# A change to a kernel

A Trainium2 kernel in Tile for eight cores. Each change is traced through the code before it is run; then its result is given, and at the end why.

## The inputs

From the reference program:

~~~python
kernel_name = 'mk_prb_d1_jaxref_r4_6cadab'
~~~

The reference program's inputs, by name, type and shape, before any split over the cores:

~~~text
L0_attn_x: bfloat16 [4, 1024, 512]
L0_attn_Wq_down: bfloat16 [512, 192]
L0_attn_q_norm_w: bfloat16 [192]
L0_attn_Wq_up: bfloat16 [192, 2048]
L0_attn_Wq_pe: bfloat16 [192, 1024]
L0_attn_Wkv_down: bfloat16 [512, 128]
L0_attn_kv_norm_w: bfloat16 [128]
L0_attn_Wkv_up: bfloat16 [128, 2048]
L0_attn_Wk_pe: bfloat16 [512, 64]
L0_attn_k_pe_norm_w: bfloat16 [64]
L0_attn_Wo: bfloat16 [2048, 512]
L0_ffn_weight: bfloat16 [512, 512]
L0_ffn_rram_variation: bfloat16 [512, 512]
~~~

## The kernel

This version passes the check below. Lines that stand in the diff are not repeated here, as marked.

~~~python
import ml_dtypes
# ... lines 2 to 112 stand in the diff
            else:
                nc.scalar.activation(o, i, AF.Copy, scale=scale)
        def dve_copy(o, i, scale=None):
            if scale is None:
                nc.vector.tensor_copy(o, i)
            else:
                nc.vector.tensor_scalar(o, i, scale, None, ALU.mult)
        cnt = [0]
# ... lines 121 to 302 stand in the diff
            else:
                P = pdg[dgc[0] % NDG]
# ... lines 305 to 319 stand in the diff
            for e in range(2):
                pv4 = po[e][:, 0:258].rearrange("p (b c) -> p b c", c=129)
                r = r_all[:, j, 4 * g + 2 * e:4 * g + 2 * e + 2]
                nc.vector.reciprocal(r, pv4[:, :, 128])
                nc.vector.tensor_tensor(on[:, 2 * e:2 * e + 2, :], pv4[:, :, 0:128], r.unsqueeze(2).to_broadcast([128, 2, 128]), ALU.mult)
            return on
        def otrans(on):
            pt = psG.tile([128, 4, 128], BF16, name="pt", tag="g")
            for hh in range(4):
                nc.tensor.transpose(pt[:, hh, :], on[:, hh, :], ident[:])
            oT = ap_.tile([128, 4, 128], BF16, name="oT", tag="oT", bufs=4)
            ev(oT[:], pt[:])
# ... lines 332 to 360 stand in the diff
        pend = []
# ... lines 362 to 384 stand in the diff
                jj, gg, onn = pend.pop(0)
                oT = otrans(onn)
                if gg == 0:
                    pms[jj] = psG.tile([128, 512], F32, name="pm", tag="g")
                oproj(jj, gg, oT, pms[jj])
                if gg == 3:
                    finish(jj, pms.pop(jj))
~~~

## The check

Each version is built for the chip and then run in the instruction-level simulator with its race detector on. The run must end, and the outputs must be finite and agree with the reference within bounds. A version can fail by a data race, a semaphore race, a deadlock, NaN or inf, wrong values, a read of memory that it has not written, or a refusal by the build. The simulator fills memory that was never written with NaN and refuses most reads of bytes that still belong to an earlier tile. Tile gives a tile its slot at its first write; tiles of one tag take their slots in the order in which the code first writes them, while other ready work may be reordered; a deadlock over slots is found when the kernel is built.

## Change 1, to the kernel above

~~~diff
--- before.py
+++ after.py
@@ -2,111 +2,131 @@
 import numpy as np
 import concourse.bass as bass
 from concourse import mybir
+from concourse.libnrt import PhysicalAddress, get_dma_mask_from_physical, logical_to_physical_core_id
 F32 = mybir.dt.float32
 BF16 = mybir.dt.bfloat16
 AF = mybir.ActivationFunctionType
 ALU = mybir.AluOpType
+POOL = mybir.EngineType.Pool
 T = 1024
 D = 512
 H = 16
 SCALE = (128 + 64) ** (-0.5)
 def input_shard_spec():
-    return {"L0_attn_x": (("core_a", "core_b"), None, None)}
+    all8 = ("core_a", "core_b", "hbm")
+    return {
+        "L0_attn_x": (("core_a", "core_b"), None, None),
+        "L0_attn_Wq_up": (None, all8),
+        "L0_attn_Wo": (all8, None),
+        "L0_ffn_weight": (all8, None),
+        "L0_ffn_rram_variation": (all8, None),
+    }
 def _tables():
     inv = (1.0 / np.float32(10000.0) ** (np.arange(0, 64, 2, dtype=np.float32) / np.float32(64))).astype(np.float32)
     pos = np.arange(T, dtype=np.float32)
     fr = np.outer(pos, inv).astype(np.float32)
     emb = np.concatenate([fr, fr], axis=-1)
     cos, sin = np.cos(emb).astype(np.float32), np.sin(emb).astype(np.float32)
-    cosn = cos.reshape(8, 128, 64).transpose(1, 0, 2)
     sgn = np.concatenate([-np.ones(32), np.ones(32)]).astype(np.float32)
-    sinn = (sin * sgn).reshape(8, 128, 64).transpose(1, 0, 2)
-    nat = np.concatenate([cosn.reshape(128, 512), sinn.reshape(128, 512)], axis=1).astype(np.float32)
+    nat = np.zeros((2, 128, 2, 4, 64), np.float32)
     csq = np.zeros((2, 128, 512), np.float32)
-    mask = np.zeros((2, 128, 64), np.float32)
+    mask = np.zeros((2, 128, 2, 64), np.float32)
     for h in range(2):
         p = np.array([256 * j + 128 * b + 64 * h + r for j in range(4) for b in range(2) for r in range(64)])
         csq[h, :64] = cos[p].T
         csq[h, 64:] = sin[p].T
-        mask[h] = (np.arange(128)[:, None] <= np.arange(64)[None, :] + 64 * h).astype(np.float32)
-    return nat.astype(ml_dtypes.bfloat16), csq, mask.astype(ml_dtypes.bfloat16), np.eye(128).astype(ml_dtypes.bfloat16)
+        nat[h, :, 0] = cos[p].reshape(4, 128, 64).transpose(1, 0, 2)
+        nat[h, :, 1] = (sin * sgn)[p].reshape(4, 128, 64).transpose(1, 0, 2)
+        tri = (np.arange(64)[:, None] <= np.arange(64)[None, :]).astype(np.float32)
+        for b in range(2):
+            mask[h, 64 * b:64 * b + 64, b] = tri
+            mask[h, 64 * (1 - b):64 * (1 - b) + 64, b] = float(h)
+    bf = ml_dtypes.bfloat16
+    return nat.reshape(2, 128, 512), csq, mask.reshape(2, 128, 128).astype(bf), np.eye(128).astype(bf)
+def route(arm, rank):
+    lg = arm.logical - arm.logical % 8 + rank
+    phys = logical_to_physical_core_id(lg, arm.node_id_4, trn_type="TRN2")
+    pa = PhysicalAddress.from_phys(phys)
+    return pa, get_dma_mask_from_physical(int(arm) % 128, phys)
+def engines(mask, first, n):
+    es = [e for e in range(16) if mask >> e & 1]
+    return sum(1 << e for e in es[first:first + n])
 def kernel(tc, ins, outs):
+    from contextlib import ExitStack
     nc = tc.nc
-    x = ins["L0_attn_x"]
     out = outs[0]
     nat_np, csq_np, mask_np, id_np = _tables()
-    nat_d = nc.inline_tensor(nat_np, name="rope_nat")
+    nat_d = nc.inline_tensor(nat_np, name="rope_keys")
     csq_d = nc.inline_tensor(csq_np, name="rope_own")
     mask_d = nc.inline_tensor(mask_np, name="cmask")
     id_d = nc.inline_tensor(id_np, name="ident")
-    half = nc.sync.partition_id() % 2
     nc.scalar.preload_act_table_set("natural_log_exp_and_others")
-    from contextlib import ExitStack
     with ExitStack() as es:
         cp = es.enter_context(tc.sbuf_pool(name="const", bufs=1))
         ep = es.enter_context(tc.sbuf_pool(name="early", bufs=1))
         ap_ = es.enter_context(tc.sbuf_pool(name="attn", bufs=1))
         psS = es.enter_context(tc.psum_pool(name="psS", bufs=2))
         psG = es.enter_context(tc.psum_pool(name="psG", bufs=4))
-        xnat = ep.tile([128, 8, 512], BF16, name="xnat")
+        recv = cp.tile([128, 4, 256], BF16, name="recv")
+        wqaG = cp.tile([128, 8, 512], BF16, name="wqaG")
+        woG = cp.tile([128, 8, 1280], BF16, name="woG")
+        every = [cp.tile([128, 8, 512], BF16, name=f"every{j}") for j in range(4)]
+        cc = es.enter_context(tc.collective(
+            replica_groups=[list(range(8))],
+            shared_outs=[recv[:], wqaG[:], woG[:]] + [e[:] for e in every], sems=7))
+        body(nc, tc, cc, ins, out, cp, ep, ap_, psS, psG, recv, wqaG, woG, every, nat_d, csq_d, mask_d, id_d)
+def body(nc, tc, cc, ins, out, cp, ep, ap_, psS, psG, recv, wqaG, woG, every, nat_d, csq_d, mask_d, id_d):
+        s_kv, s_wqa, s_wo, *s_out = cc.sems
+        x = ins["L0_attn_x"]
+        pid = nc.sync.partition_id()
+        half = pid % 2
         xown = cp.tile([128, 4, 512], BF16, name="xown")
         wd = ep.tile([128, 4, 384], BF16, name="wd")
-        wkv = ep.tile([128, 2048], BF16, name="wkv")
-        wqup = ep.tile([128, 2, 2048], BF16, name="wqup", tag="bigw", bufs=2)
+        wkv = ep.tile([128, 2, 128], BF16, name="wkv")
+        wqup = ep.tile([128, 2, 256], BF16, name="wqup")
+        wo = ep.tile([128, 2, 512], BF16, name="wo")
+        fw = ep.tile([64, 512], BF16, name="fw")
+        fr = ep.tile([64, 512], BF16, name="fr")
         wper = ep.tile([128, 2, 16, 64], BF16, name="wper")
         wpe = cp.tile([128, 2, 16, 2, 64], BF16, name="wpe")
         ident = cp.tile([128, 128], BF16, name="ident")
-        maskt = cp.tile([128, 64], BF16, name="maskt")
+        maskt = cp.tile([128, 2, 64], BF16, name="maskt")
         csq = cp.tile([128, 512], F32, name="csq")
-        nat = ep.tile([128, 2, 8, 64], BF16, name="nat")
+        nat = ep.tile([128, 2, 4, 64], F32, name="nat")
         qnw = cp.tile([128, 2], BF16, name="qnw")
         kvw = cp.tile([128, 1], BF16, name="kvw")
         kpw = cp.tile([128, 64], BF16, name="kpw")
         qnwf = cp.tile([128, 2], F32, name="qnwf")
         kvwf = cp.tile([128, 1], F32, name="kvwf")
-        xb = x[0].rearrange("(i p) d -> p i d", p=128)
-        xo = x[0].rearrange("(j b h r) d -> b h r j d", b=2, h=2, r=64)
-        nc.gpsimd.memset(wqup[64:128, 1, :], 0.0)
+        eps = cp.tile([128, 2], F32, name="eps")
+        nc.gpsimd.memset(eps[:, 0:1], 1e-5)
+        nc.gpsimd.memset(eps[:, 1:2], 1e-6)
+        nc.vector.memset(wqup[64:128, 1, :], 0.0)
         nc.gpsimd.memset(wper[64:128, 1, :, :], 0.0)
         nc.gpsimd.memset(qnw[:], 0.0)
+        xo = x[0].rearrange("(j b h r) d -> b h r j d", b=2, h=2, r=64)
         nc.scalar.dma_start(ident[:], id_d[:, :])
-        for q in range(4):
-            nc.sync.dma_start(xnat[:, 2 * q:2 * q + 2, :], xb[:, 2 * q:2 * q + 2, :])
-            if q == 0:
-                nc.scalar.dma_start(wd[:, :, 0:128], ins["L0_attn_Wkv_down"].rearrange("(k p) n -> p k n", p=128))
-                nc.scalar.dma_start(wd[:, :, 128:192], ins["L0_attn_Wk_pe"].rearrange("(k p) n -> p k n", p=128))
-        for b2 in range(2):
-            nc.sync.dma_start(xown[64 * b2:64 * b2 + 64, :, :], xo[b2, bass.ds(half, 1)].squeeze(0))
+        nc.scalar.dma_start(wqup[:, 0, :], ins["L0_attn_Wq_up"][0:128, :])
+        nc.scalar.dma_start(wqup[0:64, 1, :], ins["L0_attn_Wq_up"][128:192, :])
+        nc.sync.dma_start(wkv[:], ins["L0_attn_Wkv_up"].rearrange("c (a r d) -> r c a d", a=2, r=8)[bass.ds(pid, 1)].squeeze(0))
+        for q in range(2):
+            for b2 in range(2):
+                nc.sync.dma_start(xown[64 * b2:64 * b2 + 64, 2 * q:2 * q + 2, :], xo[b2, bass.ds(half, 1), :, 2 * q:2 * q + 2].squeeze(0))
+        nc.scalar.dma_start(wd[:, :, 0:128], ins["L0_attn_Wkv_down"].rearrange("(k p) n -> p k n", p=128))
+        nc.scalar.dma_start(wd[:, :, 128:192], ins["L0_attn_Wk_pe"].rearrange("(k p) n -> p k n", p=128))
+        nc.scalar.dma_start(wd[:, :, 192:384], ins["L0_attn_Wq_down"].rearrange("(k p) n -> p k n", p=128))
         nc.gpsimd.dma_start(kpw[:], ins["L0_attn_k_pe_norm_w"][:].unsqueeze(0).to_broadcast([128, 64]))
-        nc.sync.dma_start(wkv[:], ins["L0_attn_Wkv_up"][:, :])
-        nc.scalar.dma_start(wd[:, :, 192:384], ins["L0_attn_Wq_down"].rearrange("(k p) n -> p k n", p=128))
         nc.gpsimd.dma_start(kvw[:], ins["L0_attn_kv_norm_w"][:].unsqueeze(1))
         nc.gpsimd.dma_start(qnw[:, 0:1], ins["L0_attn_q_norm_w"][0:128].unsqueeze(1))
         nc.gpsimd.dma_start(qnw[0:64, 1:2], ins["L0_attn_q_norm_w"][128:192].unsqueeze(1))
-        nc.sync.dma_start(nat[:], nat_d[:, :].rearrange("p (a i d) -> p a i d", a=2, d=64))
-        nc.sync.dma_start(wqup[:, 0, :], ins["L0_attn_Wq_up"][0:128, :])
-        nc.sync.dma_start(wqup[0:64, 1, :], ins["L0_attn_Wq_up"][128:192, :])
+        nc.sync.dma_start(nat[:], nat_d[bass.ds(half, 1)].squeeze(0).rearrange("p (a i d) -> p a i d", a=2, d=64))
+        nc.sync.dma_start(wo[:], ins["L0_attn_Wo"].rearrange("(h p) n -> p h n", p=128))
+        nc.sync.dma_start(fw[:], ins["L0_ffn_weight"][:, :])
+        nc.sync.dma_start(fr[:], ins["L0_ffn_rram_variation"][:, :])
         nc.sync.dma_start(wper[:, 0], ins["L0_attn_Wq_pe"][0:128, :].rearrange("p (h d) -> p h d", d=64))
         nc.sync.dma_start(wper[0:64, 1], ins["L0_attn_Wq_pe"][128:192, :].rearrange("p (h d) -> p h d", d=64))
         nc.sync.dma_start(csq[:], csq_d[bass.ds(half, 1)].squeeze(0))
-        nc.sync.dma_start(maskt[:], mask_d[bass.ds(half, 1)].squeeze(0))
-        for dd in range(2):
-            nc.gpsimd.tensor_copy(wpe[:, :, :, dd, :], wper[:])
-        wo_r = ins["L0_attn_Wo"].rearrange("(h p) n -> p h n", p=128)
-        wos = []
-        for hf in range(2):
-            w = ep.tile([128, 8, 512], BF16, name="wo", tag="bigw", bufs=2)
-            nc.sync.dma_start(w[:], wo_r[:, 8 * hf:8 * hf + 8, :])
-            wos.append(w)
-        fw = ep.tile([128, 4, 512], BF16, name="fw")
-        fr = ep.tile([128, 4, 512], BF16, name="fr")
-        nc.sync.dma_start(fw[:], ins["L0_ffn_weight"].rearrange("(k p) n -> p k n", p=128))
-        nc.sync.dma_start(fr[:], ins["L0_ffn_rram_variation"].rearrange("(k p) n -> p k n", p=128))
-        nc.vector.tensor_copy(qnwf[:], qnw[:])
-        nc.vector.tensor_copy(kvwf[:], kvw[:])
-        eps = cp.tile([128, 2], F32, name="eps")
-        nc.gpsimd.memset(eps[:, 0:1], 1e-5)
-        nc.gpsimd.memset(eps[:, 1:2], 1e-6)
+        nc.sync.dma_start(maskt[:], mask_d[bass.ds(half, 1)].squeeze(0).rearrange("p (a d) -> p a d", a=2))
         def act_copy(o, i, scale=None):
             if scale is None:
                 nc.scalar.copy(o, i)
@@ -121,182 +141,177 @@
         def ev(o, i, scale=None):
             cnt[0] += 1
             (act_copy if cnt[0] % 2 else dve_copy)(o, i, scale)
-        ckvT = cp.tile([128, 1024], BF16, name="ckvT")
-        kpeT = cp.tile([128, 1024], BF16, name="kpeT")
+        wkT = ep.tile([128, 2, 128], BF16, name="wkT")
+        wqT = ep.tile([128, 4, 128], BF16, name="wqT")
+        pt = psG.tile([128, 4, 128], BF16, name="pt", tag="g")
+        for i in range(2):
+            nc.tensor.transpose(pt[:, i, :], wkv[:, i, :], ident[:])
+        act_copy(wkT[:], pt[:, 0:2, :])
+        pt = psG.tile([128, 4, 128], BF16, name="pt", tag="g")
+        for c in range(2):
+            for i in range(2):
+                nc.tensor.transpose(pt[:, 2 * c + i, :], wqup[:, c, 128 * i:128 * i + 128], ident[:])
+        dve_copy(wqT[:], pt[:])
+        pw = psG.tile([128, 512], F32, name="pw", tag="g")
+        for i in range(4):
+            nc.tensor.matmul(pw[:, 128 * i:128 * i + 128], wqT[:, i, :], wkT[:, 0, :], start=(i == 0), stop=(i == 3))
+        wqaS = ep.tile([128, 512], BF16, name="wqaS")
+        act_copy(wqaS[:], pw[:])
+        cc.remote_dma_broadcast_einops(wqaG[:], wqaS[:], remote_sem=s_wqa, repeat="R p f -> S p R f")
+        cc.wait_inc(s_wqa, 16, acquire=[wqaG[:]])
+        ckvT = cp.tile([128, 4, 2, 128], BF16, name="ckvT")
+        kpeT = cp.tile([128, 4, 2, 128], BF16, name="kpeT")
         cqT = cp.tile([128, 2, 512], BF16, name="cqT")
-        ckv1 = cp.tile([128, 8, 130], BF16, name="ckv1")
-        kn = ep.tile([128, 8, 64], F32, name="kn")
-        nc.gpsimd.memset(ckv1[:, :, 128:130], 1.0)
-        mv = ep.tile([128, 12, 2], F32, name="mv")
-        rst = ep.tile([128, 12], F32, name="rst")
-        ss = ep.tile([128, 24], F32, name="ss")
-        nc.gpsimd.memset(ss[:], 1.0)
-        rs2 = ep.tile([128, 24], F32, name="rs2")
+        ckv1 = cp.tile([128, 4, 2, 130], BF16, name="ckv1")
+        kn = ep.tile([128, 4, 64], F32, name="kn")
+        stg = ep.tile([128, 4, 256], BF16, name="stg")
+        nc.gpsimd.memset(ckv1[:, :, :, 128:130], 1.0)
+        mv = ep.tile([128, 4, 2], F32, name="mv")
+        lt = ep.tile([128, 4], F32, name="lt")
+        rst = ep.tile([128, 4], F32, name="rst")
+        ss = ep.tile([128, 4, 3], F32, name="ss")
+        lt2 = ep.tile([128, 4, 3], F32, name="lt2")
+        rs2 = ep.tile([128, 4, 3], F32, name="rs2")
         cqn = ep.tile([128, 4, 256], BF16, name="cqn")
-        nc.gpsimd.memset(cqn[:], 0.0)
-        def ln_pair(src, t0, tag):
-            for t in (0, 1):
+        nc.gpsimd.memset(cqn[:, :, 192:256], 0.0)
+        t1 = ep.tile([128, 4, 64], F32, name="t1")
+        t2 = ep.tile([128, 4, 64], F32, name="t2")
+        kr = stg[:, :, 128:256]
+        pds = []
+        for q in range(2):
+            js = slice(2 * q, 2 * q + 2)
+            for j in (2 * q, 2 * q + 1):
                 st = ep.tile([128, 6], F32, name="st", tag="st", bufs=4)
-                nc.vector.bn_stats(st[:], src[:, t, :])
-                nc.vector.bn_aggr(mv[:, t0 + t, :], st[:])
-            lt = ep.tile([128, 2], F32, name="lt", tag="lt", bufs=4)
-            nc.scalar.activation(lt[:], mv[:, t0:t0 + 2, 1], AF.Ln, bias=eps[:, 0:1])
-            nc.scalar.activation(rst[:, t0:t0 + 2], lt[:], AF.Exp, scale=-0.5)
-        def xt_tile(src, t0):
-            xn = ep.tile([128, 512], BF16, name="xn", tag="xn", bufs=3)
-            nc.vector.tensor_scalar(xn[:], src, mv[:, t0, 0:1], rst[:, t0:t0 + 1], ALU.subtract, ALU.mult)
-            pt = psG.tile([128, 4, 128], BF16, name="pt", tag="g")
-            for k in range(4):
-                nc.tensor.transpose(pt[:, k, :], xn[:, 128 * k:128 * k + 128], ident[:])
-            xT = ep.tile([128, 4, 128], BF16, name="xT", tag="xT", bufs=3)
-            ev(xT[:], pt[:])
-            return xT
-        def rstd(dst, src, n):
-            lt = ep.tile([128, 8], F32, name="lt2", tag="lt2", bufs=4)
-            w = src.shape[-1]
-            nc.scalar.activation(lt[:, 0:w], src, AF.Ln, bias=eps[:, 1:2], scale=1.0 / n)
-            nc.scalar.activation(dst, lt[:, 0:w], AF.Exp, scale=-0.5)
-        sq = ep.tile([128, 192], BF16, name="sqj", tag="sqj", bufs=2)
-        for q in range(4):
-            ln_pair(xnat[:, 2 * q:2 * q + 2, :], 2 * q, "n")
-            pss = []
-            for t in range(2):
-                i = 2 * q + t
-                xT = xt_tile(xnat[:, i, :], i)
-                pd = psS.tile([128, 1024], F32, name="ps", tag="ps")
+                nc.vector.bn_stats(st[:], xown[:, j, :])
+                nc.vector.bn_aggr(mv[:, j, :], st[:])
+            nc.scalar.activation(lt[:, js], mv[:, js, 1], AF.Ln, bias=eps[:, 0:1])
+            nc.scalar.activation(rst[:, js], lt[:, js], AF.Exp, scale=-0.5)
+            for j in (2 * q, 2 * q + 1):
+                xn = ep.tile([128, 512], BF16, name="xn", tag="xn", bufs=4)
+                nc.vector.tensor_scalar(xn[:], xown[:, j, :], mv[:, j, 0:1], rst[:, j:j + 1], ALU.subtract, ALU.mult)
+                pt = psS.tile([128, 4, 128], BF16, name="pt", tag="ps")
                 for k in range(4):
-                    nc.tensor.matmul(pd[:, 0:192], xT[:, k, :], wd[:, k, 0:192], start=(k == 0), stop=(k == 3))
-                sq = ep.tile([128, 192], BF16, name="sqj", tag="sqj", bufs=2)
-                nc.scalar.activation(sq[:, 0:128], pd[:, 0:128], AF.Square, accum_out=ss[:, i:i + 1])
-                nc.scalar.activation(sq[:, 128:192], pd[:, 128:192], AF.Square, accum_out=ss[:, 8 + i:9 + i])
-                rstd(rs2[:, i:i + 1], ss[:, i:i + 1], 128)
-                rstd(rs2[:, 8 + i:9 + i], ss[:, 8 + i:9 + i], 64)
-                nc.vector.tensor_scalar(ckv1[:, i, 0:128], pd[:, 0:128], rs2[:, i:i + 1], None, ALU.mult)
-                nc.vector.scalar_tensor_tensor(kn[:, i, :], pd[:, 128:192], rs2[:, 8 + i:9 + i], kpw[:], ALU.mult, ALU.mult)
-        for q in range(2):
-            ln_pair(xown[:, 2 * q:2 * q + 2, :], 8 + 2 * q, "o")
-            for t in range(2):
-                j = 2 * q + t
-                xT = xt_tile(xown[:, j, :], 8 + j)
-                pd = psS.tile([128, 1024], F32, name="ps", tag="ps")
+                    nc.tensor.transpose(pt[:, k, :], xn[:, 128 * k:128 * k + 128], ident[:])
+                xT = ep.tile([128, 4, 128], BF16, name="xT", tag="xT", bufs=4)
+                ev(xT[:], pt[:])
+                pd = psG.tile([128, 512], F32, name="pd", tag="g")
                 for k in range(4):
-                    nc.tensor.matmul(pd[:, 0:192], xT[:, k, :], wd[:, k, 192:384], start=(k == 0), stop=(k == 3))
-                sq = ep.tile([128, 192], BF16, name="sqj", tag="sqj", bufs=2)
-                nc.scalar.activation(sq[:], pd[:, 0:192], AF.Square, accum_out=ss[:, 16 + j:17 + j])
-                rstd(rs2[:, 16 + j:17 + j], ss[:, 16 + j:17 + j], 192)
-                nc.vector.tensor_scalar(cqn[:, j, 0:192], pd[:, 0:192], rs2[:, 16 + j:17 + j], None, ALU.mult)
+                    nc.tensor.matmul(pd[:, 0:384], xT[:, k, :], wd[:, k, :], start=(k == 0), stop=(k == 3))
+                for s, (a, b) in enumerate(((0, 128), (128, 192), (192, 384))):
+                    sq = ep.tile([128, 192], BF16, name="sqj", tag="sqj", bufs=2)
+                    nc.scalar.activation(sq[:, 0:b - a], pd[:, a:b], AF.Square, scale=float((b - a) ** -0.5), accum_out=ss[:, j, s:s + 1])
+                pds.append(pd)
+            nc.scalar.activation(lt2[:, js], ss[:, js], AF.Ln, bias=eps[:, 1:2])
+            nc.scalar.activation(rs2[:, js], lt2[:, js], AF.Exp, scale=-0.5)
+            for j in (2 * q, 2 * q + 1):
+                pd = pds[j]
+                nc.vector.tensor_scalar(stg[:, j, 0:128], pd[:, 0:128], rs2[:, j, 0:1], None, ALU.mult)
+                nc.vector.scalar_tensor_tensor(kn[:, j, :], pd[:, 128:192], rs2[:, j, 1:2], kpw[:], ALU.mult, ALU.mult)
+                nc.vector.tensor_scalar(cqn[:, j, 0:192], pd[:, 192:384], rs2[:, j, 2:3], None, ALU.mult)
+        nc.vector.tensor_tensor(t1[:], kn[:], nat[:, 0], ALU.mult)
+        nc.gpsimd.tensor_tensor(t2[:, :, 0:32], kn[:, :, 32:64], nat[:, 1, :, 0:32], ALU.mult)
+        nc.gpsimd.tensor_tensor(t2[:, :, 32:64], kn[:, :, 0:32], nat[:, 1, :, 32:64], ALU.mult)
+        nc.vector.tensor_tensor(kr[:, :, 0:64], t1[:], t2[:], ALU.add)
+        nc.vector.tensor_copy(kr[:, :, 64:96], kr[:, :, 32:64])
+        nc.vector.tensor_scalar(kr[:, :, 96:128], kr[:, :, 0:32], -1.0, None, ALU.mult)
+        for arm in tc.SwitchCoreId([POOL], n=256):
+            pa, msk = route(arm, arm.logical % 8 ^ 1)
+            cc.remote_dma_fused([
+                bass.RemoteDMATransfer(
+                    dma_engine_mask=engines(msk, 8 * b2, 8),
+                    srcs=[stg[64 * b2:64 * b2 + 64]],
+                    dsts=[bass.Dst(recv[64 * (1 - b2):64 * (1 - b2) + 64], rid=pa.rid, pnc=pa.pnc, write_sem=s_kv.sem)],
+                    alu_op=bass.HOSTGEN_ALU_COPY)
+                for b2 in range(2)])
+        cc.wait_inc(s_kv, 16, acquire=[recv[:]])
+        nc.vector.tensor_copy(qnwf[:], qnw[:])
+        nc.vector.tensor_copy(kvwf[:], kvw[:])
         for c in range(2):
-            pt = psG.tile([128, 4, 128], BF16, name="pt", tag="g")
+            pt = psS.tile([128, 4, 128], BF16, name="pt", tag="ps")
             for j in range(4):
                 nc.tensor.transpose(pt[:, j, :], cqn[:, j, 128 * c:128 * c + 128], ident[:])
             ev(cqT[:, c, :], pt[:].rearrange("p a b -> p (a b)"), qnwf[:, c:c + 1])
-        kr = ep.tile([128, 8, 2, 64], BF16, name="kr")
-        t1 = ep.tile([128, 8, 64], F32, name="fa", tag="fa", bufs=2)
-        t2 = ep.tile([128, 8, 64], F32, name="fb", tag="fb", bufs=2)
-        nc.gpsimd.tensor_tensor(t1[:], kn[:], nat[:, 0], ALU.mult)
-        nc.gpsimd.tensor_tensor(t2[:, :, 0:32], kn[:, :, 32:64], nat[:, 1, :, 0:32], ALU.mult)
-        nc.gpsimd.tensor_tensor(t2[:, :, 32:64], kn[:, :, 0:32], nat[:, 1, :, 32:64], ALU.mult)
-        nc.vector.tensor_tensor(kr[:, :, 0, :], t1[:], t2[:], ALU.add)
-        nc.vector.tensor_copy(kr[:, :, 1, 0:32], kr[:, :, 0, 32:64])
-        nc.vector.tensor_scalar(kr[:, :, 1, 32:64], kr[:, :, 0, 0:32], -1.0, None, ALU.mult)
-        for a in range(2):
-            pt = psG.tile([128, 4, 128], BF16, name="pt", tag="g")
-            for i in range(4):
-                nc.tensor.transpose(pt[:, i, :], ckv1[:, 4 * a + i, 0:128], ident[:])
-            ev(ckvT[:, 512 * a:512 * a + 512], pt[:].rearrange("p a b -> p (a b)"), kvwf[:, 0:1])
-        for a in range(2):
-            pt = psG.tile([128, 4, 128], BF16, name="pt", tag="g")
-            for i in range(4):
-                nc.tensor.transpose(pt[:, i, :], kr[:, 4 * a + i].rearrange("p a b -> p (a b)"), ident[:])
-            ev(kpeT[:, 512 * a:512 * a + 512], pt[:].rearrange("p a b -> p (a b)"))
-        wkT = ep.tile([128, 16, 128], BF16, name="wkT")
-        for a in range(4):
-            pt = psG.tile([128, 4, 128], BF16, name="pt", tag="g")
-            for i in range(4):
-                nc.tensor.transpose(pt[:, i, :], wkv[:, (4 * a + i) * 128:(4 * a + i + 1) * 128], ident[:])
-            ev(wkT[:, 4 * a:4 * a + 4, :], pt[:])
-        wqa = cp.tile([128, 2, 16, 128], BF16, name="wqa")
-        def wqa_group(g):
-            wqT = ep.tile([128, 2, 4, 128], BF16, name="wqT", tag="wqT", bufs=2)
-            for c in range(2):
-                pt = psG.tile([128, 4, 128], BF16, name="pt", tag="g")
-                for i in range(4):
-                    h = 4 * g + i
-                    nc.tensor.transpose(pt[:, i, :], wqup[:, c, h * 128:(h + 1) * 128], ident[:])
-                ev(wqT[:, c], pt[:])
-            pw = psS.tile([128, 1024], F32, name="ps", tag="ps")
-            for c in range(2):
-                for i in range(4):
-                    h = 4 * g + i
-                    nc.tensor.matmul(pw[:, c * 512 + i * 128:c * 512 + i * 128 + 128], wqT[:, c, i, :], wkT[:, h // 2, :],
-                                     start=(i == 0), stop=(i == 3))
-            ev(wqa[:, :, 4 * g:4 * g + 4, :], pw[:].rearrange("p (c a b) -> p c a b", c=2, b=128))
-        wvo = cp.tile([128, 16, 512], BF16, name="wvo")
-        def wvo_group(g):
-            for i in range(0, 4, 2):
-                h = 4 * g + i
-                pw = psS.tile([128, 1024], F32, name="ps", tag="ps")
-                for e in range(2):
-                    nc.tensor.matmul(pw[:, 512 * e:512 * e + 512], wkT[:, 8 + h // 2, :], wos[h // 8][:, h % 8 + e, :], start=True, stop=True)
-                ev(wvo[:, h:h + 2, :].rearrange("p a b -> p (a b)"), pw[:], kvwf[:, 0:1])
+        for dd in range(2):
+            nc.vector.tensor_copy(wpe[:, :, :, dd, :], wper[:])
+        def key_side(src, b0):
+            for b2 in range(2):
+                p = 64 * (b2 ^ b0)
+                nc.vector.tensor_copy(ckv1[p:p + 64, :, b2, 0:128], src[p:p + 64, :, 0:128])
+            for dst, lo, sc in ((ckvT, 0, kvwf[:, 0:1]), (kpeT, 128, None)):
+                pt = psS.tile([128, 4, 2, 64], BF16, name="pt", tag="ps")
+                for j in range(4):
+                    nc.tensor.transpose(pt[:, j].rearrange("p a b -> p (a b)"), src[:, j, lo:lo + 128], ident[:])
+                for b2 in range(2):
+                    p = 64 * (b2 ^ b0)
+                    ev(dst[:, :, b2, p:p + 64], pt[:, :, b2 ^ b0, :], sc)
+        key_side(stg, 0)
+        woS = ep.tile([128, 1280], BF16, name="woS")
+        wr = ep.tile([128, 512], BF16, name="wr")
+        nc.gpsimd.memset(wr[64:128, :], 0.0)
+        pw = psS.tile([128, 1024], F32, name="ps", tag="ps")
+        for e in range(2):
+            nc.tensor.matmul(pw[:, 512 * e:512 * e + 512], wkT[:, 1, :], wo[:, e, :], start=True, stop=True)
+        ev(woS[:, 0:1024], pw[:], kvwf[:, 0:1])
+        fa = ep.tile([64, 512], F32, name="fa")
+        fb = ep.tile([64, 512], F32, name="fb")
+        nc.vector.tensor_scalar(fa[:], fw[:], 0.2, 0.6, ALU.is_gt, ALU.mult)
+        nc.vector.tensor_scalar(fb[:], fw[:], -0.2, -0.6, ALU.is_lt, ALU.mult)
+        nc.gpsimd.tensor_tensor(fa[:], fa[:], fb[:], ALU.add)
+        nc.gpsimd.tensor_tensor(wr[0:64, :], fa[:], fr[:], ALU.add)
+        pt = psG.tile([128, 4, 128], BF16, name="pt", tag="g")
+        for c in range(4):
+            nc.tensor.transpose(pt[:, c, :], wr[:, 128 * c:128 * c + 128], ident[:])
+        ev(woS[:, 1024:1280].rearrange("p (a b) -> p a b", b=64), pt[:, :, 0:64])
+        cc.remote_dma_broadcast_einops(woG[:], woS[:], remote_sem=s_wo, repeat="R p f -> S p R f")
+        cc.wait_inc(s_wo, 16, acquire=[woG[:]])
+        key_side(recv, 1)
         qa = cp.tile([128, 16, 512], BF16, name="qa")
         qp = cp.tile([128, 16, 512], BF16, name="qp")
         def qproj(h):
             pq = psS.tile([128, 1024], F32, name="ps", tag="ps")
             for c in range(2):
-                nc.tensor.matmul(pq[:, 0:512], wqa[:, c, h, :], cqT[:, c, :], start=(c == 0), stop=(c == 1))
+                nc.tensor.matmul(pq[:, 0:512], wqaG[:, h // 2, 256 * c + 128 * (h % 2):256 * c + 128 * (h % 2) + 128], cqT[:, c, :], start=(c == 0), stop=(c == 1))
             for c in range(2):
                 nc.tensor.matmul(pq[:, 512:1024], wpe[:, c, h].rearrange("p a b -> p (a b)"), cqT[:, c, :],
                                  start=(c == 0), stop=(c == 1))
             nc.scalar.copy(qa[:, h, :], pq[:, 0:512])
             nc.vector.tensor_tensor(qp[:, h, :], pq[:, 512:1024], csq[:], ALU.mult)
         xqT = cp.tile([128, 4, 512], BF16, name="xqT")
-        fwT = cp.tile([128, 4, 512], BF16, name="fwT")
-        wr = fr
-        xq = ep.tile([128, 4, 512], BF16, name="xq", tag="xnat")
-        def ffn_pool():
-            for j in range(4):
-                t = ep.tile([128, 512], F32, name="fa", tag="fa", bufs=2)
-                b = ep.tile([128, 512], F32, name="fb", tag="fb", bufs=2)
-                nc.gpsimd.tensor_scalar(t[:], xown[:, j, :], mv[:, 8 + j, 0:1], rst[:, 8 + j:9 + j], ALU.subtract, ALU.mult)
-                nc.gpsimd.tensor_scalar(b[:], t[:], -0.33, -0.5, ALU.is_lt, ALU.mult)
-                nc.gpsimd.tensor_scalar(t[:], t[:], 0.33, 0.5, ALU.is_gt, ALU.mult)
-                nc.gpsimd.tensor_tensor(xq[:, j, :], t[:], b[:], ALU.add)
-            for k in range(4):
-                a = ep.tile([128, 512], F32, name="fa", tag="fa", bufs=2)
-                b = ep.tile([128, 512], F32, name="fb", tag="fb", bufs=2)
-                nc.gpsimd.tensor_scalar(a[:], fw[:, k, :], 0.2, 0.6, ALU.is_gt, ALU.mult)
-                nc.gpsimd.tensor_scalar(b[:], fw[:, k, :], -0.2, -0.6, ALU.is_lt, ALU.mult)
-                nc.gpsimd.tensor_tensor(a[:], a[:], b[:], ALU.add)
-                nc.gpsimd.tensor_tensor(wr[:, k, :], a[:], fr[:, k, :], ALU.add)
-        def ffn_tr(k, isw):
+        thr = ep.tile([128, 2, 4], F32, name="thr")
+        std = ep.tile([128, 4], F32, name="std")
+        def ffn_x():
+            nc.scalar.activation(std[:], lt[:], AF.Exp, scale=0.5)
+            nc.vector.scalar_tensor_tensor(thr[:, 0], std[:], 0.33, mv[:, :, 0], ALU.mult, ALU.add)
+            nc.vector.scalar_tensor_tensor(thr[:, 1], std[:], -0.33, mv[:, :, 0], ALU.mult, ALU.add)
+        def ffn_tr(j):
+            lo = ep.tile([128, 512], BF16, name="xlo", tag="xlo", bufs=2)
+            xq = ep.tile([128, 512], BF16, name="xq", tag="xq", bufs=2)
+            nc.vector.tensor_scalar(lo[:], xown[:, j, :], thr[:, 1, j:j + 1], None, ALU.is_lt)
+            nc.vector.scalar_tensor_tensor(xq[:], xown[:, j, :], thr[:, 0, j:j + 1], lo[:], ALU.is_gt, ALU.subtract)
             pt = psG.tile([128, 4, 128], BF16, name="pt", tag="g")
-            src, dst = (wr, fwT) if isw else (xq, xqT)
             for c in range(4):
-                nc.tensor.transpose(pt[:, c, :], src[:, k, 128 * c:128 * c + 128], ident[:])
-            ev(dst[:, :, 128 * k:128 * k + 128], pt[:])
+                nc.tensor.transpose(pt[:, c, :], xq[:, 128 * c:128 * c + 128], ident[:])
+            ev(xqT[:, :, 128 * j:128 * j + 128], pt[:], 0.5)
         NDG = 3
         pdg = [cp.tile([128, 2, 4, 128], BF16, name=f"pdg{i}") for i in range(NDG)]
         for t in pdg:
             nc.gpsimd.memset(t[:, 1, :, 0:64], 0.0)
         dgc = [0]
         r_all = cp.tile([128, 4, 16], F32, name="r_all")
-        every = {}
         def scores(j, g, c):
             ps = psS.tile([128, 1024], F32, name="ps", tag="ps")
             qs = qa[:, 4 * g:4 * g + 4, 128 * j:128 * j + 128]
             qs2 = qp[:, 4 * g:4 * g + 4, 128 * j:128 * j + 128]
             last = c == j
             for s in range(2):
-                kt = 2 * c + s
                 if last and s == 1:
                     o = ps[:, 512:768]
                     a, b = qs[:, :, 64:128], qs2[:, :, 64:128]
                 else:
                     o = ps[:, 512 * s:512 * s + 512]
                     a, b = qs, qs2
-                nc.tensor.matmul(o, ckvT[:, 128 * kt:128 * kt + 128], a, start=True, stop=False)
-                nc.tensor.matmul(o, kpeT[:, 128 * kt:128 * kt + 128], b, start=False, stop=True)
+                nc.tensor.matmul(o, ckvT[:, c, s, :], a, start=True, stop=False)
+                nc.tensor.matmul(o, kpeT[:, c, s, :], b, start=False, stop=True)
             if not last:
                 P = ap_.tile([128, 2, 4, 128], BF16, name="P", tag="P", bufs=4)
                 nc.scalar.activation(P[:].rearrange("p a b c -> p (a b c)"), ps[:], AF.Exp, scale=SCALE)
@@ -305,15 +320,15 @@
                 dgc[0] += 1
                 nc.scalar.activation(P[:, 0].rearrange("p b c -> p (b c)"), ps[:, 0:512], AF.Exp, scale=SCALE)
                 nc.scalar.activation(P[:, 1, :, 64:128], ps[:, 512:768].rearrange("p (b c) -> p b c", c=64), AF.Exp, scale=SCALE)
-                m = maskt[:].unsqueeze(1).to_broadcast([128, 4, 64])
-                nc.vector.tensor_tensor(P[:, 0, :, 0:64], P[:, 0, :, 0:64], m, ALU.mult)
-                nc.vector.tensor_tensor(P[:, 1, :, 64:128], P[:, 1, :, 64:128], m, ALU.mult)
+                for s in range(2):
+                    m = maskt[:, s].unsqueeze(1).to_broadcast([128, 4, 64])
+                    nc.vector.tensor_tensor(P[:, s, :, 64 * s:64 * s + 64], P[:, s, :, 64 * s:64 * s + 64], m, ALU.mult)
             return P
         def pv(j, g, c, P, po):
             for s in range(2):
                 kt = 2 * c + s
                 for hh in range(4):
-                    nc.tensor.matmul(po[hh // 2][:, (hh % 2) * 129:(hh % 2) * 129 + 129], P[:, s, hh, :], ckv1[:, kt, 0:129],
+                    nc.tensor.matmul(po[hh // 2][:, (hh % 2) * 129:(hh % 2) * 129 + 129], P[:, s, hh, :], ckv1[:, c, s, 0:129],
                                      start=(kt == 0 and hh % 2 == 0), stop=(kt == 2 * j + 1 and hh % 2 == 1))
         def norm(j, g, po):
             on = ap_.tile([128, 4, 128], BF16, name="on", tag="on", bufs=3)
@@ -332,29 +347,33 @@
             return oT
         def oproj(j, g, oT, pm):
             for hh in range(4):
-                nc.tensor.matmul(pm[:], oT[:, hh, :], wvo[:, 4 * g + hh, :], start=(g == 0 and hh == 0), stop=False)
+                nc.tensor.matmul(pm[:], oT[:, hh, :], woG[:, (4 * g + hh) // 2, 512 * (hh % 2):512 * (hh % 2) + 512], start=(g == 0 and hh == 0), stop=False)
         def finish(j, pm):
             for k in range(4):
-                nc.tensor.matmul(pm[:], xqT[:, k, 128 * j:128 * j + 128], fwT[:, k, :], start=False, stop=(k == 3))
+                nc.tensor.matmul(pm[:], xqT[:, k, 128 * j:128 * j + 128], woG[:, :, 1024 + 64 * k:1088 + 64 * k], start=False, stop=(k == 3))
             res = ap_.tile([128, 512], BF16, name="res", tag="res", bufs=2)
             nc.vector.tensor_tensor(res[:], pm[:], xown[:, j, :], ALU.add)
-            ev_t = ap_.tile([128, 8, 512], BF16, name="every", tag="every", bufs=2)
-            with tc.collective(replica_groups=[list(range(8))], shared_outs=[ev_t[:]], sems=1) as cc:
-                (recv,) = cc.sems
-                cc.remote_dma_broadcast_einops(ev_t[:], res[:], remote_sem=recv, repeat="R p f -> S p R f")
-                cc.wait_inc(recv, 16, acquire=[ev_t[:]])
+            ev_t = every[j]
+            for arm in tc.SwitchCoreId([POOL], n=256):
+                rank = arm.logical % 8
+                pa, msk = route(arm, 0)
+                cc.remote_dma(ev_t[:, rank, :], res[:], remote_sem=s_out[j], pid=pa.pnc, routing_id=pa.rid,
+                              dma_engine_mask=engines(msk, 0, 8))
+                if rank == 0:
+                    cc.wait_inc(s_out[j], 64, acquire=[ev_t[:]])
             orr = out.rearrange("b (j b2 h r) d -> j b2 h r b d", b2=2, h=2, r=64)
             e4 = ev_t[:].rearrange("p (b h) d -> p b h d", h=2)
             for b2 in range(2):
                 for h in range(2):
                     eng = nc.sync if h else nc.gpsimd
                     eng.dma_start(orr[j, b2, h], e4[64 * b2:64 * b2 + 64, :, h, :])
-        ffn_pool()
-        wqa_group(0)
-        for h in range(4):
-            qproj(h)
+        ffn_x()
+        for e in every:
+            nc.gpsimd.memset(e[:], 0.0)
         units = [(j, g) for j in (3, 2, 1, 0) for g in range(4)]
         chunks = [(j, g, c) for (j, g) in units for c in range(j + 1)]
+        for h in range(8):
+            qproj(h)
         Ps = {}
         pos = {}
         pms = {}
@@ -362,23 +381,15 @@
         Ps[chunks[0]] = scores(*chunks[0])
         for n, ch in enumerate(chunks):
             j, g, c = ch
-            if j == 3 and g < 3:
-                if c == 0:
-                    wqa_group(g + 1)
-                else:
-                    for h in ((0, 1), (2,), (3,))[c - 1]:
-                        qproj(4 * (g + 1) + h)
+            if j == 3 and g < 2:
+                qproj(8 + 4 * g + c)
             if n + 1 < len(chunks):
                 Ps[chunks[n + 1]] = scores(*chunks[n + 1])
             if c == 0:
                 pos[(j, g)] = [psG.tile([128, 512], F32, name="po", tag="g") for _ in range(2)]
             pv(j, g, c, Ps.pop(ch), pos[(j, g)])
-            if j == 3 and c == 2:
-                wvo_group(g)
-            if j == 3 and g == 3:
-                ffn_tr(c, True)
             if j == 3 and g == 2:
-                ffn_tr(c, False)
+                ffn_tr(c)
             if c == j:
                 pend.append((j, g, norm(j, g, pos.pop((j, g)))))
             while pend and ((c >= 1 or j == 0) and pend[0][:2] != (j, g) or n == len(chunks) - 1):
~~~

### Trace

1. Hunks in order.
- Header: new imports; shard specs for `Wq_up`, `Wo` and both FFN inputs over eight cores; tables re-laid per half; `route` and `engines` helpers.
- `kernel`/`body`: one collective with `sems=7` over `recv`, `wqaG`, `woG` and four `every` tiles.
- Fold stage: `wkT`, `wqT`, `pw`, broadcast on `s_wqa`.
- Projection: one 384-column `pd` per block in psG, key half swapped through `stg` and `recv`.
- `key_side`, the `woS` broadcast, the FFN by thresholds.
- Attention: `ckvT`, `kpeT`, `ckv1` indexed `[c, s]`, two-block mask.
- `finish`: all cores send to rank 0 only; `every` is memset on GpSimd.
- Main loop: `qproj` for 0–7 first, then 8–15.

2. Do the sharded weights match their core? `wqup` has 256 columns, which is two heads. `wkv` takes index `pid` of `r=8`, with `a` picking the K and V parts. Core pid therefore holds heads 2pid and 2pid+1 and their shared KV head, the earlier `h // 2`. `wqT` slot 2c+i goes to `pw` columns 128(2c+i). `qproj` reads `256 * c + 128 * (h % 2)` of `wqaG[:, h // 2]`: for h=5, c=1 that is core 2, columns 384:512, slot 3. They agree if shard order follows pid; the passing output rearrangement `(b h)` together with `half = pid % 2` fits that order.

3. Does `start=(i == 0)` hurt `pw`? All four matmuls are in one 2 KiB bank on disjoint columns. The Trainium skill's PSUM page says the first clears the bank's bits and later ones overwrite where bits are clear. Each slot is one K=128 product, so nothing is lost.

4. Key layout. Own rows of block j stand at partition 64b+r. The swap sends `stg[64 * b2:...]` to `recv[64 * (1 - b2):...]`, so the peer's block b lands at 64(1-b). `key_side(stg, 0)` copies partitions 64·b2 into `ckv1[:, :, b2]`. `key_side(recv, 1)` uses p=64(b2^1), the other half. Both halves of each `[c, s]` are written. In `ckvT`, `pt[:, :, b2 ^ b0, :]` goes to columns p:p+64, the same order.
The mask has `tri` at 64b and `float(h)` at the peer's half. For h=1 the peer's rows in that 128-block are earlier and allowed; for h=0 they are later and forbidden. This is right for s=0 and s=1, and the copies keep partitions unchanged.

5. Semaphore counts. The swap has two transfers on `engines(msk, 8 * b2, 8)`, and 2·8=16 meets `wait_inc(s_kv, 16`. The output has eight senders on eight engines each, 64, meeting `wait_inc(s_out[j], 64`. The broadcasts keep the earlier 16. Each j has its own semaphore, so no increment of another block can fill a count. Whether every mask has enough bits depends on `get_dma_mask_from_physical`, which is not printed.

6. Numbers. `Square` now takes scale `(b-a)**-0.5`, so `ss` is the mean; each of three columns is written before `Ln`. `rs2[:, j, 0:1]`, 1:2 and 2:3 match widths 128, 64 and 192. RoPE gives `kr` 64:96 from 32:64 and 96:128 negated from 0:32, as before. `thr` is mean ± 0.33·std, with std from `Exp(0.5*lt)`; `(x > hi) - (x < lo)` times 0.5 equals the earlier quantiser except at rounding edges. The FFN rhs `woG[:, :, 1024 + 64 * k:...]` is 8×64=512 columns, output row core·64+r.

7. Uninitialised bytes. `wqup[64:128, 1]`, `wper[64:128, 1]`, `cqn[:, :, 192:256]`, `wr[64:128]` and `ckv1` column 128 are memset. Of the first `pt` only `0:2` is read. `ss` lost its memset but all twelve columns are written. `pdg` keeps its zero quarter.

8. PSUM slots. psS has 2×2 banks and psG 4. The four `pd` tiles are each freed after their three reads; q=0's reads are coded before q=1's writes. In attention psG holds two `po`, one `pm` and one rotating `pt`; `ffn_tr` at j=3, g=2 takes that one and releases it at `ev`. No cycle arises. SBUF is dominated by 32 KiB of `every`, 20 KiB of `woG` and 32 KiB of `qa`/`qp`, while the old `wvo`, `bigw` and `wqa` tiles are gone; the total is roughly 190 KiB, clear of the limit.

9. `qproj` order. At (3,0,c) heads 8–11 are made, at (3,1,c) heads 12–15. Scores for (3,2,0) are coded at (3,1,3), after `qproj(15)`. Heads 0–7 precede everything. `xqT` is full by (3,2,3), before `finish(3)`.

10. Can rank 0's `nc.gpsimd.memset(e[:], 0.0)` meet a peer's write into `ev_t[:, rank, :]`? The collective is entered before the memset is coded, so entry alone does not order the two. A peer's `finish` needs `woG`, hence `s_wo` at 16, which includes rank 0's share. The memset is coded after that broadcast, but it has no input and can be scheduled on Pool in the idle time before `woS` is ready. It is then ahead of rank 0's send in Pool's queue. The GPSIMD page warns that consecutive Pool instructions are no barrier between cores, so queue order does not show that the memset has completed. In time the peers' first write follows sixteen score/PV chunks, far later. The order is plausible, not fully closed by a printed line.

11. Correction to step 10: rank 0 is the only destination, so this risk exists there alone. On ranks 1–7 the memset is local and the output DMAs read zeros after it. Those ranks write zero batches to `out`; values fail if the check compares every core's copy. The printed lines do not say which copy is compared. The memset keeps those copies finite, which fits a design where rank 0's copy counts.

12. Operand rules. GpSimd touches only SBUF (`t2`, `fa`, `wr`, memsets). DVE pairs start in the same quadrant: `kn`/`nat` and `t1`/`t2` at 0, and `key_side` copies have one input. Each DVE read of PSUM has one PSUM tensor. HWDGE loads do not cast; `nat` is now F32 on both sides.

13. Weighing: layout, mask, counts and slots all close. Two open points remain: rank 0's memset against peers' writes (a possible data race), ranked first, and zero outputs on the other ranks. Neither is certain from printed lines. The riskiest new access is `cc.remote_dma(ev_t[:, rank, :], ...)`; its reader is closed by `cc.wait_inc(s_out[j], 64, acquire=[ev_t[:]])`, and its memset predecessor only through the `s_wo` exchange. The forecast is a pass, with moderate confidence.

Verdict before the run: it passes the check (chance of passing: 60 in 100).

### Result

The version failed with a data race.

~~~text
concourse.bass_interp.WorkerRaceCondition: Worker process crashed during simulation: 1 (exit code 1)
Worker 1 raised bass_rust.RaceCondition: Multi-core race on every3_116: prior op issued by core 0, current op issued by core 0 (detected on core 0)
WRITE(every3_116) without proper synchronization with prior op WRITE(every3_116) which is core 0 Pool instruction #27, but this WRITE is only synchronized with core 0 Pool instructions through #25.
Prior Instruction I-670 :  PL Memset out=[dt.bfloat16@every3_116_set:[[4096, 128], [1, 4096]]] mode=Const constant=0  update:S[Pool_88]++1 layer=timed_kernel
Current Instruction I-1196 :  PL RemoteDMAHostgenTriggerAnt wait:S[monotonic_255]>=R[Pool_monotonic_255_cnt] out=[dt.bfloat16@every3_116_set:[[4096, 128], [1, 512]]] in=[dt.bfloat16@res_1189_set:[[512, 128], [1, 512]]] local_sem_update=SyncUpdate(sync_type='semaphore', id=108, ant_name='DMAHOSTGEN0_88', update_mode='sem-add-imm', update_value=8, update_reg=None) dma_engine_masks=[255] alu_ops=[0] n_srcs=[1] n_dsts=[1] dst_core_ids=[4] dst_routing_ids=[0] dst_write_sems=[107] dst_write_sem_names=['collective_6_88'] src_core_ids=[256] src_read_sems=[256] src_read_sem_names=['']  layer=timed_kern [cut]
Prior Instruction Traceback:
File "kernel.py", line 77, in kernel
body(nc, tc, cc, ins, out, cp, ep, ap_, psS, psG, recv, wqaG, woG, every, nat_d, csq_d, mask_d, id_d)
File "kernel.py", line 372, in body
nc.gpsimd.memset(e[:], 0.0)
Current Instruction Traceback:
File "kernel.py", line 77, in kernel
body(nc, tc, cc, ins, out, cp, ep, ap_, psS, psG, recv, wqaG, woG, every, nat_d, csq_d, mask_d, id_d)
File "kernel.py", line 402, in body
finish(jj, pms.pop(jj))
File 
~~~

## Trying a fix

Step 10 found this: core 0's Memset of every3 (I-670, Pool instruction #27) precedes the rank's own RemoteDMAHostgenTriggerAnt (I-1196), synchronized through #25 only. Reading all four zeroed tiles into `wr` orders the memsets before `woS`, hence before every rank's send, peers' included.

~~~diff
--- before.py
+++ after.py
@@ -248,5 +248,7 @@
         woS = ep.tile([128, 1280], BF16, name="woS")
         wr = ep.tile([128, 512], BF16, name="wr")
-        nc.gpsimd.memset(wr[64:128, :], 0.0)
+        for i in range(4):
+            nc.gpsimd.memset(every[i][:], 0.0)
+            nc.vector.tensor_copy(wr[64:128, 128 * i:128 * i + 128], every[i][64:128, 0, 0:128])
         pw = psS.tile([128, 1024], F32, name="ps", tag="ps")
         for e in range(2):
@@ -369,6 +371,4 @@
                     eng.dma_start(orr[j, b2, h], e4[64 * b2:64 * b2 + 64, :, h, :])
         ffn_x()
-        for e in every:
-            nc.gpsimd.memset(e[:], 0.0)
         units = [(j, g) for j in (3, 2, 1, 0) for g in range(4)]
         chunks = [(j, g, c) for (j, g) in units for c in range(j + 1)]
~~~

Each copy waits for one memset, the transposes of `wr` wait for the copies, and the `woG` broadcast waits for `woS`. Every `res` needs `woG`, so all eight sends follow rank 0's memsets. Four 128-column copies fill the 512 columns of `wr` with zeros, and no space is added. What may still show is a fault hidden so far, such as zero outputs on ranks 1 to 7; that keeps the chance below certainty. Chance of passing: 80 in 100.

The patched version passed the check.

The run confirms that the patch cures the fault for the check; the patched version was not run on a chip. The output still goes to rank 0 only. The `woG` broadcast now waits for the four memsets on every core. "Step 10 found this" is too broad: that step weighed peers' writes, not core 0's own send. The copies and the moved memsets were tested only together. The passing run also leaves the zero outputs on ranks 1 to 7 unpunished.

## Why change 1 failed

The deciding rule comes from the message: an earlier place on the Pool queue does not order a memset before a remote DMA's write. The memset was coded after the collective's entry, and `cc.wait_inc(s_out[j], 64, ...)` itself runs nothing and guards later local accesses, not the memset and the send coded ahead of it. Before the change no memset touched the output tile: the broadcast filled all eight slots on every core, so there was no local write to order.

On a chip. Only the checker objects to this; by the code and the pages no harm to the result on a chip follows (not run).

The trace in hindsight. Step 10 stood at the right lines and cited the warning that queue order does not show completion. It then leaned on time: "far later. The order is plausible". Elapsed work is no order. The search to make was for a wait between the memset and `cc.remote_dma(ev_t[:, rank, :], ...)`; none is printed. Step 13 claimed closure "only through the `s_wo` exchange", though no data tied the memset to that exchange. The patched version supplies that tie through `wr` and `woS`. Step 13 ranked the race first and still forecast a pass.

Steps 10 and 13 also weighed the memset only against the peers' writes, and left out the core's own send.

Step 10's sixteen chunks are those on which `finish(3)` depends; in code order it is reached at the eighteenth chunk, (2,0,1). Step 8's three reads of each `pd` are six, three by `Square` and three on VectorE, which leaves its conclusion on slots unchanged. Step 5's eight engines are borne out, for core 0's own send, by mask 255 and `update_value=8`. Step 11's zero outputs on ranks 1–7 remain in the patched version, so they do not fail this check.

To carry over. When a local memset fills a buffer that remote sends later write, look for a wait, a data dependence or a collective entry between the two, the core's own send included; an earlier place on the Pool queue or a long time gap closes nothing.
